# A change to a kernel

A Trainium2 kernel in raw Bass. Each change is traced through the code before it is run; then its result is given, and at the end why.

## The inputs

From the reference program:

~~~python
kernel_name = 'mk_gnn_resnorm_d2_gnn_r8_7d9b43'
_drawn_inputs = setup_inputs
def setup_inputs(seed: int=0):
    np.random.seed(seed)
    _w = jnp.asarray
    def _rec_inputs():
        import jax
        import jax.numpy as jnp
        _gk = jax.random.key(seed)
        x = 0.0001712 + 1 * jax.random.normal(jax.random.fold_in(_gk, 1), (12500, 16), jnp.float32)
        src = jax.random.randint(jax.random.fold_in(_gk, 2), (400000,), 0, 12500, jnp.int32)
        dst = jax.random.randint(jax.random.fold_in(_gk, 3), (400000,), 0, 12500, jnp.int32)
        _o = jnp.argsort(dst, stable=True)
        src = src[_o]
        dst = dst[_o]
        return (x, src, dst)
    x, src, dst = _rec_inputs()
    def _L0_gnn_setup():
        import jax, jax.numpy as jnp
        import numpy as np
        STALK_DIM = 16
        N_NODES = 6250
        N_EDGES = 50000
        HIDDEN = 64
        key = jax.random.key(seed)
        k1, k2, k3, k4 = jax.random.split(key, 4)
        d = STALK_DIM
        x = jax.random.normal(k1, (N_NODES, d), dtype=jnp.float32)
        edge_index = jax.random.randint(k2, (2, N_EDGES), 0, N_NODES, dtype=jnp.int64)
        W1 = jax.random.normal(k3, (HIDDEN, 2 * d), dtype=jnp.float32) * (1.0 / np.sqrt(2 * d))
        b1 = jnp.zeros((HIDDEN,), dtype=jnp.float32)
        W2 = jax.random.normal(k4, (d, HIDDEN), dtype=jnp.float32) * (1.0 / np.sqrt(HIDDEN))
        b2 = jnp.zeros((d,), dtype=jnp.float32)
        return {'x': x, 'edge_index': edge_index, 'W1': W1, 'b1': b1, 'W2': W2, 'b2': b2}
    _L0_gnn_all = _L0_gnn_setup()
    _L0_gnn_in = {k: v for k, v in _L0_gnn_all.items() if k in ('W1', 'b1', 'W2', 'b2')}
    del _L0_gnn_all
    def _L1_gnn_setup():
        import jax, jax.numpy as jnp
        import numpy as np
        key = jax.random.key(seed)
        k1, k2, k3, k4 = jax.random.split(key, 4)
        N, E, D = (12500, 400000, 16)
        x = jax.random.normal(k1, (N, D), dtype=jnp.float32)
        edge_index = jax.random.randint(k2, (2, E), 0, N, dtype=jnp.int64)
        s = 1.0 / np.sqrt(D)
        W1 = jax.random.normal(k3, (D, 16), dtype=jnp.float32) * s
        b1 = jnp.zeros((16,), dtype=jnp.float32)
        W2 = jax.random.normal(k4, (16, 16), dtype=jnp.float32) * s
        b2 = jnp.zeros((16,), dtype=jnp.float32)
        return {'x': x, 'edge_index': edge_index, 'W1': W1, 'b1': b1, 'W2': W2, 'b2': b2}
    _L1_gnn_all = _L1_gnn_setup()
    _L1_gnn_in = {k: v for k, v in _L1_gnn_all.items() if k in ('W1', 'b1', 'W2', 'b2')}
    del _L1_gnn_all
    return {'x': x, 'src': src, 'dst': dst, 'L0_gnn_W1': _L0_gnn_in['W1'], 'L0_gnn_b1': _L0_gnn_in['b1'], 'L0_gnn_W2': _L0_gnn_in['W2'], 'L0_gnn_b2': _L0_gnn_in['b2'], 'L1_gnn_W1': _L1_gnn_in['W1'], 'L1_gnn_b1': _L1_gnn_in['b1'], 'L1_gnn_W2': _L1_gnn_in['W2'], 'L1_gnn_b2': _L1_gnn_in['b2']}
def setup_inputs(seed=0):
    import zlib
    import numpy as np
    out = dict(_drawn_inputs(seed))
    spreads = {'L0_gnn_b1': (0.0, 0.8),
     'L0_gnn_b2': (0.0, 0.53),
     'L1_gnn_b1': (0.0, 0.1),
     'L1_gnn_b2': (0.0, 0.1)}
    factors = {}
    for name, (base, spread) in spreads.items():
        noise = np.random.default_rng([zlib.crc32(name.encode()), seed]).standard_normal(out[name].shape)
        drawn = base * np.exp(spread * noise) if base else spread * noise
        out[name] = jnp.asarray(drawn.astype(out[name].dtype))
    for name, factor in factors.items():
        out[name] = (out[name] * factor).astype(out[name].dtype)
    return out
~~~

## The kernel

This version passes the check below. Parts that the changes do not touch are left out, as marked.

~~~python
import numpy as np
import concourse.bass as bass
import concourse.mybir as mybir
from contextlib import ExitStack
def ceil_div(a, b):
    return -(-a // b)
def gnn_kernel(nc, x, src, dst, mlp_w1, mlp_b1, mlp_w2, mlp_b2, gcn_w1, gcn_b1, gcn_w2, gcn_b2, out):
    F32, I32, BF16, F16 = mybir.dt.float32, mybir.dt.int32, mybir.dt.bfloat16, mybir.dt.float16
    ALU, ACT, AX = mybir.AluOpType, mybir.ActivationFunctionType, mybir.AxisListType
    P = 128
    N, D = x.shape
    E = src.shape[0]
    HID = mlp_w1.shape[0]
    EP = E // P
    T = 25
    GROUPS = EP // T
    SLOTS = 4
    STEP = T * SLOTS
    ITERS = GROUPS // SLOTS
    TP = 8
    TD = T - TP
    QUAD, QUADS, PAIRS = 4, TP // 4, TP // 2
    CHUNK = EP // 25
    assert EP * P == E and GROUPS * T == EP and ITERS * SLOTS + 1 == GROUPS
    assert 2 * HID == P and 2 * D == 32 and EP % 25 == 0
    BANKS = 2
    BATCH = 5
    BATCHES = T // BATCH
    BANK = 512
    SUBS = ceil_div(T, BANK // P)
    PARTS = [range(j * T // SUBS, (j + 1) * T // SUBS) for j in range(SUBS)]
    assert all(len(c) * P <= BANK for c in PARTS)
    NB = ceil_div(N, P)
    PER = P // D
    NG = ceil_div(NB, PER)
    NBP = NG * PER
    NPAD = NB * P
    TAIL = N - (NB - 1) * P
    KT = PER
    NQ = NBP // KT
    R = D + 1
    COPIES = BATCH
    SKIP = 1 << 14
    FAR = 1 << 20
    assert SKIP >= NPAD and FAR >= E
    LN_EPS, DEG_MIN, NORM_MIN = 1e-5, 1e-5, 1e-24
    ctx = ExitStack()
    with ctx:
        ctx.enter_context(nc.allow_non_contiguous_dma(reason="small transposed weights"))
        def sb(name, shape, dt=F32):
            return ctx.enter_context(nc.sbuf_tensor(name, shape, dt))
        def sem(name):
            return ctx.enter_context(nc.semaphore(name))
        def sems(name):
            return [sem(f"{name}{k}") for k in range(SLOTS)]
        def dram(name, shape):
            return nc.dram_tensor(name, shape, F32, kind="Internal").ap()
# ... lines 58 to 61 left out
        src_sums = [dram(f"src_sum{c}", [NPAD, D]) for c in range(COPIES)]
# ... lines 63 to 72 left out
        HOT_WORDS = QUADS * KT * QUAD * P // 2
        early = sb("early", [P, HOT_WORDS])
        hot = early[:, :].bitcast(BF16).rearrange("p (q c e) -> p q c e", q=QUADS, c=KT)
        zeros = early[:, 0:CHUNK * R]
        iota_lo = early[:, CHUNK * R + 1:CHUNK * R + 1 + P * T // 2].bitcast(BF16).rearrange("p (j t) -> p j t", t=T)
        assert CHUNK * R + 1 + P * T // 2 <= HOT_WORDS
        low_row = sb("low_row", [P, QUAD * P], F16)
        parts = sb("parts", [P, KT, 3, NQ * R], BF16)
        picked_sb = sb("picked_sb", [P, 2 * NQ * R])
        ident_h = sb("ident_h", [P, P], F16)
        slot_id = sb("slot_id", [P, KT])
        high_id = sb("high_id", [P, NQ], F16)
        iota_f = sb("iota_f", [P, P])
        ident = sb("ident", [P, P])
        before = sb("before", [P, P])
# ... lines 88 to 97 left out
        gcn_b = [sb(f"gcn_b{l}", [P, D]) for l in (1, 2)]
        WORDS = 2 * EP + T * P + T * NB + 64
        shared = sb("shared", [P, WORDS])
        half = shared[:, :].bitcast(BF16)
        lohi = [[half[:, (2 * e + h) * EP:(2 * e + h + 1) * EP] for h in range(2)] for e in range(2)]
        hot_at = 4 * EP
        hot_lo = [half[:, hot_at + e * P * T:hot_at + (e + 1) * P * T].rearrange("p (j t) -> p j t", t=T)
                  for e in range(2)]
        hot_at += 2 * P * T
        hot_hi = [half[:, hot_at + e * NB * T:hot_at + (e + 1) * NB * T].rearrange("p (j t) -> p j t", t=T)
                  for e in range(2)]
        split_i = shared[:, 2 * EP:3 * EP].bitcast(I32)
        same = shared[:, 0:T * P].bitcast(BF16).rearrange("p (b t e) -> p b t e", b=2, e=P)
        at = T * P
        pairs = []
# ... lines 113 to 120 left out
        PW = (0, R, R + D, R + 2 * D)
# ... lines 122 to 138 left out
        xsd = sb("xsd", [P, SLOTS, T, 2 * R])
        first_tab = sb("first_tab", [P, R])
        xd_in = sb("xd_in", [P, SLOTS, T, R])
        rows = xd_in[:, :, :, :].rearrange("p k t c -> p (k t c)")[:, 0:SLOTS * T * D].rearrange(
            "p (k t c) -> p k t c", k=SLOTS, t=T)
        xt = sb("xt", [2 * D, BANK])
        hid = sb("hid", [P, BANK])
        node_x = sb("node_x", [P, NBP, D])
        node_tab = sb("node_tab", [P, NBP, R + 1])
        node_t = node_tab[:, :, :].rearrange("p h c -> p (h c)")[:, 0:NBP * D].rearrange("p (h c) -> p h c", c=D)
        agg = sb("agg", [P, NB, D])
        wide_tmp = sb("wide_tmp", [P, NBP * R])
        tmp = wide_tmp[:, 0:NB * D].rearrange("p (h c) -> p h c", c=D)
        node_h = sb("node_h", [P, NBP, D])
        cnt = sb("cnt", [P, 2, NB])
        start = sb("start", [P, NB])
        total = sb("total", [P, NB])
        start_i = sb("start_i", [P, NB], I32)
        end_i = sb("end_i", [P, NB], I32)
        has_in = sb("has_in", [P, NB])
# ... lines 159 to 164 left out
        ps = ctx.enter_context(nc.psum_tensor("ps", [P, 8 * BANK], F32))
        ps_xt = ps[0:2 * D, 0:BANK]
        ps_eq = ps[:, BANK:2 * BANK].rearrange("p (t e) -> p t e", e=P)
        ps_h = ps[:, 2 * BANK:3 * BANK]
        ps_mg = ps[:, 3 * BANK:3 * BANK + T * R].rearrange("p (t c) -> p t c", c=R)
        ps_v = ps[:, 4 * BANK:4 * BANK + T * 2 * D].rearrange("p (t c) -> p t c", c=2 * D)
        ps_low = ps[:, 3 * BANK:4 * BANK]
        ps_pair = [ps[:, (6 + b) * BANK:(7 + b) * BANK] for b in range(BANKS)]
        assert T * R <= BANK and T * 2 * D <= 2 * BANK and 2 * NQ * R <= BANK and QUAD * P == BANK
        ps_cnt = [ps[:, e * BANK:e * BANK + NB] for e in range(2)]
        ps_pre, ps_tot = ps[:, 2 * BANK:2 * BANK + NB], ps[:, 3 * BANK:3 * BANK + NB]
        ps_span = ps[:, 0:NB * D]
        ps_nt = ps[:, 0:NG * P]
        ps_nh = ps[:, 4 * BANK:4 * BANK + NG * P]
        edges_cleared, edges_loaded = sem("edges_cleared"), sem("edges_loaded")
        weights_cleared, weights_loaded = sem("weights_cleared"), sem("weights_loaded")
        node_cleared, node_loaded = sem("node_cleared"), sem("node_loaded")
        zeros_ready, dram_cleared = sem("zeros_ready"), sem("dram_cleared")
        consts_ready, pool_made = sem("consts_ready"), sem("pool_made")
        hot_ready, hot_free, counted = sem("hot_ready"), sem("hot_free"), sem("counted")
        prefix_in, prefix_out = sem("prefix_in"), sem("prefix_out")
        sqrt_in, sqrt_out = sem("sqrt_in"), sem("sqrt_out")
        table_ready = [sem(f"table_ready{l}") for l in range(3)]
        table_stored = [sem(f"table_stored{l}") for l in range(3)]
        starts_put, first_row = sem("starts_put"), sem("first_row")
        xd_loaded, xd_spread = sems("xd_loaded"), sem("xd_spread")
        idx_ready = [sem(f"idx_ready{l}") for l in range(3)]
# ... lines 192 to 218 left out
        xd_v = xd_rows.rearrange("(p t) c -> p t c", p=P)
# ... lines 220 to 222 left out
        def _(sp):
            sp.wait_ge(edges_cleared, 1)
            sp.dma_start(src_i[:, 0:EP], src_v).then_inc(edges_loaded, 16)
            sp.dma_start(dst_i, dst_v).then_inc(edges_loaded, 16)
            sp.dma_start(prev_last[1:P, :], dst_v[0:P - 1, EP - 1:EP]).then_inc(edges_loaded, 16)
            sp.dma_start(next_first[0:P - 1, :], dst_v[1:P, 0:1]).then_inc(edges_loaded, 16)
            sp.wait_ge(node_cleared, 1)
            sp.dma_start(node_x[:, 0:NB - 1, :], x[0:(NB - 1) * P, :].rearrange(by_lo, l=P)).then_inc(node_loaded, 16)
            sp.dma_start(node_x[0:TAIL, NB - 1, :], x[(NB - 1) * P:N, :]).then_inc(node_loaded, 16)
            sp.wait_ge(table_ready[0], 1)
            sp.dma_start(table0.rearrange(by_lo, l=P), node_tab[:, 0:NB, 0:R]).then_inc(table_stored[0], 16)
            sp.wait_ge(starts_put, 16 * NB)
            for k in range(SLOTS):
                sp.dma_start(xd_in[:, k], xd_v[:, k * T:(k + 1) * T, :]).then_inc(xd_loaded[k], 16)
                sp.sem_inc(sums_stored[0][k], 16)
            def load_rows(i, k):
                sp.wait_ge(xd_spread, i * SLOTS + (k + 1))
                sp.dma_start(xd_in[:, k], xd_v[:, bass.ds(i * STEP + (STEP + k * T), T), :]).then_inc(xd_loaded[k], 16)
            def store_sums(l, i, k):
                sp.wait_ge(sums_ready[l], i * SLOTS + (k + 1))
                sp.dma_start(runsum_v[l][:, bass.ds(i * STEP + k * T, T), :], sums[:, k]).then_inc(sums_stored[l][k], 16)
            with sp.Fori(0, ITERS - 1) as i:
                for k in range(SLOTS):
                    load_rows(i, k)
                    store_sums(0, i, k)
            load_rows(ITERS - 1, 0)
            for k in range(SLOTS):
                store_sums(0, ITERS - 1, k)
            store_sums(0, ITERS, 0)
            sp.wait_ge(merged_ready, GROUPS + 1)
            for b in range(SLOTS):
                sp.wait_ge(scattered[b], 16 * T * (ITERS + (b == 0)))
            for c in range(COPIES):
                sp.dma_start(acc_in[c], src_sums[c].rearrange(by_lo, l=P)).then_inc(acc_loaded, 16)
            for l in (1, 2):
                sp.wait_ge(table_ready[l], 1)
                sp.dma_start(tables[l - 1].rearrange(by_lo, l=P), node_t[:, 0:NB, :]).then_inc(table_stored[l], 16)
                for k in range(SLOTS):
                    sp.sem_inc(sums_stored[l][k], 16)
                with sp.Fori(0, ITERS) as i:
                    for k in range(SLOTS):
                        store_sums(l, i, k)
                store_sums(l, ITERS, 0)
            sp.wait_ge(out_ready, 1)
            sp.dma_start(out[0:(NB - 1) * P, :].rearrange(by_lo, l=P), agg[:, 0:NB - 1, :]).then_inc(out_stored, 16)
            sp.dma_start(out[(NB - 1) * P:N, :], agg[0:TAIL, NB - 1, :]).then_inc(out_stored, 16)
            sp.wait_ge(out_stored, 32)
        @block.gpsimd
        def _(pool):
            pool.memset(ident[:, :], 0.0).then_inc(pool_made, 1)
            pool.memset(before[:, :], 1.0).then_inc(pool_made, 1)
            pool.iota(iota_lo[:, :, :], pattern=[[1, P], [0, T]], base=0, channel_multiplier=0,
                      allow_small_or_imprecise_dtypes=True)
            pool.iota(iota_f[:, :], pattern=[[1, P]], base=0, channel_multiplier=0,
                      allow_small_or_imprecise_dtypes=True)
            pool.iota(slot_id[:, :], pattern=[[P, KT]], base=0, channel_multiplier=1,
                      allow_small_or_imprecise_dtypes=True)
            pool.iota(high_id[:, :], pattern=[[KT * P, NQ]], base=0, channel_multiplier=0,
                      allow_small_or_imprecise_dtypes=True)
            pool.iota(pow_i[:, :], pattern=[[0, 1]], base=127 + 63, channel_multiplier=-1)
            pool.wait_ge(pool_made, 2)
            pool.affine_select(out=ident[:, :], in_=ident[:, :], compare_op=ALU.not_equal, fill=1.0,
                               base=0, pattern=[[-1, P]], channel_multiplier=1)
            pool.affine_select(out=before[:, :], in_=before[:, :], compare_op=ALU.is_gt, fill=0.0,
                               base=0, pattern=[[1, P]], channel_multiplier=-1).then_inc(consts_ready, 1)
            def hold(semaphore, value):
                pool.wait_ge(semaphore, value)
                pool.sem_inc(pool_turn, 1)
            def gather(into, table, index):
                return pool.indirect_dma_start(out=into, out_offset=None, in_=table,
                                               in_offset=bass.IndirectOffsetOnAxis(index, 0))
            pool.wait_ge(table_stored[0], 16)
            pool.wait_ge(dram_cleared, 16 * (EP // CHUNK + COPIES))
            for h in range(NB):
                pool.indirect_dma_start(
                    out=xd_rows, out_offset=bass.IndirectOffsetOnAxis(start_i[:, h:h + 1], 0),
                    in_=node_tab[:, h, 1:R + 1], in_offset=None, bounds_check=E - 1, oob_is_err=False,
                ).then_inc(starts_put, 16)
            gather(first_tab[:, :], table0, first_i[:, :]).then_inc(first_row, 16)
            def gather_sources(k, j):
                for t in range(j * TD // BATCHES, (j + 1) * TD // BATCHES):
                    gather(xsd[:, k, t, 0:R], table0, idx[:, k, t:t + 1]).then_inc(gathered[0][k], 16)
            def scatter_messages(k, j):
                for t in range(j * BATCH, (j + 1) * BATCH):
                    pool.indirect_dma_start(
                        out=src_sums[t % COPIES], out_offset=bass.IndirectOffsetOnAxis(put_i[:, k, t:t + 1], 0),
                        in_=merged[:, k, t, :], in_offset=None, bounds_check=NPAD - 1, oob_is_err=False,
                        compute_op=ALU.add).then_inc(scattered[k], 16)
            LAG = SLOTS - 1
            def scatter_batch(i, b, j):
                if j == 0:
                    hold(merged_ready, i * SLOTS + (b + 2))
                    if b > 0:
                        hold(scattered[b - 1], i * (16 * T) + 16 * T)
                    elif not isinstance(i, int) or i > 0:
                        hold(scattered[SLOTS - 1], i * (16 * T))
                else:
                    hold(scattered[b], i * (16 * T) + 16 * BATCH * j)
                scatter_messages(b, j)
            for k in range(LAG):
                pool.wait_ge(idx_ready[0], k + 1)
                for j in range(BATCHES):
                    gather_sources(k, j)
            def gather_and_scatter(i, k, b_i, b):
                hold(idx_ready[0], i * SLOTS + (k + 1))
                for j in range(BATCHES):
                    gather_sources(k, j)
                    scatter_batch(b_i, b, j)
# ... lines 331 to 339 left out
            def gather_ends(l):
                for k in range(SLOTS):
                    pool.wait_ge(sums_stored[l][k], 16 * (ITERS + 1 + (k == 0)))
                for h in range(NB):
                    gather(agg[:, h, :], runsums[l], end_i[:, h:h + 1]).then_inc(ends_got[l], 16)
            gather_ends(0)
            for l in (1, 2):
                pool.wait_ge(table_stored[l], 16)
                def gather_rows(i, k):
                    hold(idx_ready[l], i * SLOTS + (k + 1))
                    for t in range(TD):
                        gather(rows[:, k, t, :], tables[l - 1], idx[:, k, t:t + 1]).then_inc(gathered[l][k], 16)
# ... lines 352 to 357 left out
        def _(act):
            act.wait_ge(weights_cleared, 1)
            w1_t = mlp_w1.rearrange("o f -> f o")
            w2_t = mlp_w2.rearrange("o f -> f o")
            n = 0
            for to, of in (
# ... lines 364 to 369 left out
                *((gcn_w[l][b * D:(b + 1) * D, b * D:(b + 1) * D], w)
                  for l, w in enumerate((gcn_w1, gcn_w2)) for b in range(PER)),
            ):
                act.dma_start(to, of).then_inc(weights_loaded, 16)
                n += 1
            assert n == 11 + 2 * PER
            act.wait_ge(zeros_ready, 1)
            for c in range(0, EP, CHUNK):
                act.dma_start(xd_v[:, c:c + CHUNK, :], zeros.rearrange("p (t c) -> p t c", c=R)).then_inc(dram_cleared, 16)
            for c in range(COPIES):
                act.dma_start(src_sums[c].rearrange("(p h) c -> p (h c)", p=P), zeros[:, 0:NB * D]).then_inc(dram_cleared, 16)
            def root(n):
                act.wait_ge(sqrt_in, n)
                act.activation(st[1][:, :], st[0][:, :], ACT.Sqrt).then_inc(sqrt_out, 1)
            root(1)
            root(2)
            act.wait_ge(weights_loaded, 16 * (11 + 2 * PER))
            def copy_low(l, n):
                act.wait_ge(low_ready[l], n)
                act.activation(low_row[:, :], ps_low, ACT.Copy).then_inc(low_copied[l], 1)
            def turn(g, second, first):
                for j, cols in enumerate(PARTS):
                    w = len(cols) * P
                    act.wait_ge(xt_ready, g * SUBS + (j + 1))
                    act.activation(xt[:, 0:w], ps_xt[:, 0:w], ACT.Copy).then_inc(xt_copied, 1)
                    if j == 1 and second:
                        copy_low(0, g * QUADS + 2 * QUADS)
                    if j == SUBS - 1 and first:
                        copy_low(0, g * QUADS + (2 * QUADS + 1))
                    act.wait_ge(h_ready, g * SUBS + (j + 1))
                    act.activation(hid[:, 0:w], ps_h[:, 0:w], ACT.Relu, bias=b1c[:, :]).then_inc(h_done, 1)
            for n in range(QUADS + 1):
                copy_low(0, n + 1)
# ... lines 403 to 407 left out
            for l in (1, 2):
                act.wait_ge(nt_ready, l)
                for c in range(0, NG * P, BANK):
                    e = min(c + BANK, NG * P)
                    last = act.activation(node_xt[:, c:e], ps_nt[:, c:e], ACT.Copy)
                last.then_inc(nt_copied, 1)
                with act.Fori(0, GROUPS * QUADS + 1) as n:
                    copy_low(l, n + 1)
                act.wait_ge(tanh_in, l)
                act.activation(node_h[:, 0:NB, :], agg[:, :, :], ACT.Tanh).then_inc(tanh_out, 1)
            root(4)
        @block.tensor
        def _(pe):
            pe.wait_ge(zeros_ready, 1)
            for e in range(2):
                nc.tensor.matmul(ps_cnt[e], zeros[:, 0:P], zeros[:, 0:NB], start=True, stop=False)
            with pe.Fori(0, GROUPS) as i:
                for e in range(2):
                    pe.wait_ge(hot_ready, i * 2 + (e + 1))
                    for t in range(T):
                        last = nc.tensor.matmul(ps_cnt[e], hot_lo[e][:, :, t], hot_hi[e][:, :, t], start=False, stop=False)
                    last.then_inc(hot_free, 1)
            for e in range(2):
                last = nc.tensor.matmul(ps_cnt[e], zeros[:, 0:P], zeros[:, 0:NB], start=False, stop=True)
            last.then_inc(counted, 1)
            pe.wait_ge(consts_ready, 1)
            pe.wait_ge(prefix_in, 1)
            nc.tensor.matmul(ps_pre, before[:, :], cnt[:, 1, :], start=True, stop=True)
            nc.tensor.matmul(ps_tot, ones[:, :], cnt[:, 1, :], start=True, stop=True).then_inc(prefix_out, 1)
            pe.wait_ge(weights_loaded, 16 * (11 + 2 * PER))
            def spread_low(l, k, q):
                for u in range(QUAD):
                    t = TD + q * QUAD + u
                    last = nc.tensor.matmul(ps_low[:, u * P:(u + 1) * P], low_s[:, k, t:t + 1].to_broadcast([P, P]),
                                            ident_h[:, :], start=True, stop=True)
                last.then_inc(low_ready[l], 1)
            def gather_column(l, w, u, bank):
                q, c0, at = u // QUAD, u % QUAD * P, u % 2 * NQ * w
                for c in range(KT):
                    for part in range(3):
                        last = nc.tensor.matmul(ps_pair[bank][:, at:at + NQ * w], hot[:, q, c, c0:c0 + P],
                                                parts[:, c, part, 0:NQ * w],
                                                start=c == part == 0, stop=c == KT - 1 and part == 2)
                if u % 2:
                    last.then_inc(pair_ready[l], 1)
            def count(i, k, per, more):
                return i * (SLOTS * per) + (k * per + more)
            def merge(i, k):
                pe.wait_ge(msgs_ready, count(i, k, 1, 1))
                for t in range(T):
                    for part in range(3):
                        w = R if part == 0 else D
                        last = nc.tensor.matmul(ps_mg[:, t, 0:w], same[:, k % 2, t, :], msg_parts[:, t, PW[part]:PW[part] + w],
                                                start=part == 0, stop=part == 2)
                last.then_inc(merge_ready, 1)
            def turn(i, k, merges=True, nexts=2):
                s = k % SLOTS
                columns = {0: (0,), 1: (1,), 2: (2,), 3: (3,), 4: (4, 5), 5: (6,), 6: (7,)}
# ... lines 466 to 468 left out
                def reflections(j):
                    pe.wait_ge(h_done, count(i, k, SUBS, j + 1))
                    if j == 0:
                        pe.wait_ge(v_free, count(i, k, 1, 1))
                    for u, t in enumerate(PARTS[j]):
                        last = nc.tensor.matmul(ps_v[:, t, :], hid[:, u * P:(u + 1) * P], w2c[:, :], start=True, stop=True)
                    if j == SUBS - 1:
                        last.then_inc(v_ready, 1)
                for j, cols in enumerate(PARTS):
# ... lines 478 to 503 left out
                    w = len(cols) * P
                    nc.tensor.matmul(ps_h[:, 0:w], w1c[:, :], xt[:, 0:w], start=True, stop=True).then_inc(h_ready, 1)
                reflections(SUBS - 1)
                pe.wait_ge(same_ready, count(i, k, SUBS, SUBS))
                if merges:
                    if nexts > 1:
                        pe.wait_ge(low_copied[0], count(i, k, QUADS, 2 * QUADS + 1))
                    else:
                        pe.wait_ge(low_copied[0], GROUPS * QUADS)
                    merge(i, k - 1)
            pe.wait_ge(parts_ready[0], 1)
# ... lines 515 to 533 left out
            def spans(l):
                pe.wait_ge(span_in[l], 1)
                flat = tmp[:, :, :].rearrange("p h c -> p (h c)")
                for c in range(0, NB * D, BANK):
                    e = min(c + BANK, NB * D)
                    last = nc.tensor.matmul(ps_span[:, c:e], last_lo[:, :], flat[:, c:e], start=True, stop=True)
                last.then_inc(span_out[l], 1)
            spans(0)
            for l in (1, 2):
# ... lines 543 to 552 left out
                def gather_group(i, k):
                    for q in range(QUADS):
                        pe.wait_ge(slot_hot[l], count(i, k, QUADS, q + 1))
                        if q == QUADS - 1:
                            pe.wait_ge(idx_ready[l], count(i, k, 1, 2))
                            spread_low(l, (k + 1) % SLOTS, 0)
                        else:
                            spread_low(l, k, q + 1)
                        for u in range(q * QUAD, (q + 1) * QUAD):
                            if u % 2 == 0:
                                pe.wait_ge(pair_free[l], count(i, k, PAIRS, u // 2 + 1))
                            gather_column(l, D, u, u // 2 % BANKS)
# ... lines 565 to 570 left out
                gather_group(ITERS, 0)
                pe.wait_ge(low_copied[l], GROUPS * QUADS + 1)
                spans(l)
        @block.vector
        def _(dve):
# ... lines 576 to 578 left out
            def step(ins):
                done[0] += 1
                ins.then_inc(dve_done, 1)
                dve.wait_ge(dve_done, base[0] + done[0])
            v.memset(prev_last[:, :], -1)
            v.memset(src_i[:, EP:], 0)
# ... lines 585 to 591 left out
            v.memset(node_x[:, :, :], 0.0).then_inc(node_cleared, 1)
            v.memset(zeros, 0.0).then_inc(zeros_ready, 1)
            v.memset(ones[:, :], 1.0)
            v.memset(node_tab[:, :, :], 0.0)
            step(v.memset(node_h[:, :, :], 0.0))
            dve.wait_ge(consts_ready, 1)
            v.tensor_copy(ident_h[:, :], ident[:, :])
            step(v.tensor_scalar(pow2_i[:, :], pow_i[:, :], 23, None, ALU.logical_shift_left))
# ... lines 600 to 606 left out
            v.tensor_tensor(keep[:, 1:EP], dst_i[:, 1:EP], dst_i[:, 0:EP - 1], ALU.is_equal)
            v.tensor_tensor(keep[:, 0:1], dst_i[:, 0:1], prev_last[:, :], ALU.is_equal)
            v.tensor_tensor(runs_on[:, :], dst_i[:, EP - 1:EP], next_first[:, :], ALU.is_equal)
            v.tensor_copy(first_i[:, :], dst_i[:, 0:1])
            v.tensor_scalar(last_lohi_i[:, 0:1], dst_i[:, EP - 1:EP], P - 1, None, ALU.bitwise_and)
            step(v.tensor_scalar(last_lohi_i[:, 1:2], dst_i[:, EP - 1:EP], P.bit_length() - 1, None, ALU.arith_shift_right))
            step(v.tensor_copy(last_lohi[:, :], last_lohi_i[:, :]))
            v.tensor_scalar(last_lo[:, :], iota_f[:, :], last_lohi[:, 0:1], None, ALU.is_equal)
            step(v.tensor_scalar(last_hi[:, :], iota_f[:, 0:NB], last_lohi[:, 1:2], None, ALU.is_equal))
            def one_hots(e, col):
                lo = lohi[e][0][:, bass.ds(col, T)].unsqueeze(1)
                hi = lohi[e][1][:, bass.ds(col, T)].unsqueeze(1)
                v.tensor_tensor(hot_lo[e], lo.to_broadcast([P, P, T]), iota_lo, ALU.is_equal)
                v.tensor_tensor(hot_hi[e], hi.to_broadcast([P, NB, T]), iota_lo[:, 0:NB, :], ALU.is_equal).then_inc(hot_ready, 1)
            for e in range(2):
                one_hots(e, 0)
            with dve.Fori(1, GROUPS) as i:
                for e in range(2):
                    dve.wait_ge(hot_free, i * 2 + (e - 1))
                    one_hots(e, i * T)
            dve.wait_ge(counted, 1)
            for e in range(2):
                last = v.tensor_copy(cnt[:, e, :], ps_cnt[e])
            step(last)
            def rsqrt(n, to, arg):
                dve.wait_ge(sqrt_out, n)
                step(v.reciprocal(st[2][:, :], st[1][:, :]))
                step(v.tensor_tensor(st[3][:, :], st[2][:, :], st[2][:, :], ALU.mult))
                step(v.tensor_tensor(st[3][:, :], st[3][:, :], arg, ALU.mult))
                step(v.tensor_scalar(st[3][:, :], st[3][:, :], -0.5, 1.5, ALU.mult, ALU.add))
                step(v.tensor_tensor(to, st[2][:, :], st[3][:, :], ALU.mult))
            step(v.tensor_tensor(st[0][:, :], cnt[:, 0, :], cnt[:, 1, :], ALU.add))
            v.tensor_scalar(st[0][:, :], st[0][:, :], DEG_MIN, None, ALU.max).then_inc(sqrt_in, 1)
            dve.wait_ge(sqrt_in, 1)
            rsqrt(1, dis[:, :], st[0][:, :])
            v.tensor_scalar(st[0][:, :], cnt[:, 1, :], 1.0, None, ALU.add).then_inc(sqrt_in, 1)
            dve.wait_ge(sqrt_in, 2)
            rsqrt(2, dinv[:, :], st[0][:, :])
            v.tensor_scalar(has_in[:, :], cnt[:, 1, :], 0.0, None, ALU.is_gt).then_inc(prefix_in, 1)
            dve.wait_ge(prefix_out, 1)
            step(v.tensor_copy(st[0][:, :], ps_tot))
# ... lines 648 to 657 left out
            v.tensor_copy(node_tab[:, 0:NB, R:R + 1], dis[:, :].unsqueeze(2))
            v.tensor_copy(node_tab[:, 0:NB, 0:1], dis[:, :].unsqueeze(2)).then_inc(table_ready[0], 1)
            step(v.tensor_scalar(split_i, src_i[:, 0:EP], KT * P - 1, None, ALU.bitwise_and))
            step(v.tensor_copy(low_h[:, 0:EP], split_i))
            step(v.tensor_tensor(high_h[:, 0:EP], src_i[:, 0:EP], split_i, ALU.subtract))
            def split_table(l, table, w):
# ... lines 664 to 674 left out
                dve.wait_ge(parts_ready[l], 1)
            def stage(l, k, col):
                if l == 0:
                    v.tensor_copy(src_f[:, k, :], src_i[:, bass.ds(col, T)])
                v.tensor_copy(keep_s[:, k, :], keep[:, bass.ds(col, T)])
                v.tensor_copy(low_s[:, k, :], low_h[:, bass.ds(col, T)])
                step(v.tensor_copy(high_s[:, k, :], high_h[:, bass.ds(col, T)]))
                v.tensor_tensor(high_hot[:, k, :, :], high_s[:, k, TD:].unsqueeze(2).to_broadcast([P, TP, NQ]),
                                high_id[:, :].unsqueeze(1).to_broadcast([P, TP, NQ]), ALU.is_equal)
                v.tensor_copy(idx[:, k, :], src_i[:, bass.ds(col, T)]).then_inc(idx_ready[l], 1)
            def count(i, k, per, more):
                return i * (SLOTS * per) + (k * per + more)
            def hot_rows(l, i, k, q):
                dve.wait_ge(low_copied[l], count(i, k, QUADS, q + 1))
                for c in range(KT):
                    last = v.tensor_scalar(hot[:, q, c, :], low_row[:, :], slot_id[:, c:c + 1], None, ALU.is_equal)
                last.then_inc(slot_hot[l], 1)
            def pick(l, w, i, k, pair, bank, to):
                s = k % SLOTS
                prods = picked_sb[:, 0:2 * NQ * w].rearrange("p (t b c) -> p t b c", t=2, c=w)
                dve.wait_ge(pair_ready[l], count(i, k, PAIRS, pair + 1))
                v.tensor_tensor(prods, ps_pair[bank][:, 0:2 * NQ * w].rearrange("p (t b c) -> p t b c", t=2, c=w),
                                high_hot[:, s, 2 * pair:2 * pair + 2, :].unsqueeze(3).to_broadcast([P, 2, NQ, w]),
                                ALU.mult).then_inc(pair_free[l], 1)
                dve.wait_ge(pair_free[l], count(i, k, PAIRS, pair + 1 + BANKS))
                v.tensor_reduce(to, prods.rearrange("p t b c -> p t c b"), AX.X, ALU.add).then_inc(picked[l], 1)
                dve.wait_ge(picked[l], count(i, k, PAIRS, pair + 1))
            def running_sums(l, i, k, values):
                s = k % SLOTS
                dve.wait_ge(sums_stored[l][s], (i + k // SLOTS) * 16 + 16)
                for c in range(D):
                    last = v.tensor_tensor_scan(sums[:, s, :, c], keep_s[:, s, :], values(c),
                                                sums[:, (s - 1) % SLOTS, T - 1, c:c + 1], ALU.mult, ALU.add)
                last.then_inc(sums_ready[l], 1)
                dve.wait_ge(sums_ready[l], count(i, k, 1, 1))
            def start_pass(l):
                step(v.memset(sums[:, SLOTS - 1, T - 1, :], 0.0))
                for k in range(SLOTS):
                    stage(l, k, k * T)
                dve.wait_ge(idx_ready[l], SLOTS)
                dve.sem_inc(pair_free[l], BANKS)
            split_table(0, node_tab[:, :, 0:R], R)
            step(v.tensor_copy(msg_parts[:, :, D], pow2.to_broadcast([P, T])))
            dve.sem_inc(v_free, 1)
            dve.sem_inc(merged_ready, 1)
            start_pass(0)
            dve.wait_ge(weights_loaded, 16 * (11 + 2 * PER))
            dve.wait_ge(first_row, 16)
            v.tensor_copy(xsd[:, SLOTS - 1, T - 1, R:R + D], first_tab[:, 1:R])
            step(v.tensor_copy(xsd[:, SLOTS - 1, T - 1, R + D:2 * R], first_tab[:, 0:1]))
            def spread_rows(i, k):
                s = k % SLOTS
                dve.wait_ge(xd_loaded[s], (i + k // SLOTS) * 16 + 16)
                for c in range(R):
                    last = v.tensor_tensor_scan(xsd[:, s, :, R + c], keep_s[:, s, :], xd_in[:, s, :, c],
                                                xsd[:, (s - 1) % SLOTS, T - 1, R + c:R + c + 1], ALU.mult, ALU.add)
                last.then_inc(xd_spread, 1)
                dve.wait_ge(xd_spread, count(i, k, 1, 1))
            def equal_sources(i, k, j):
                s, part = k % SLOTS, PARTS[j]
                cols, w = slice(part.start, part.stop), len(part)
                dve.wait_ge(row_ready, count(i, k, SUBS, j + 1))
                v.tensor_tensor(same[:, k % 2, cols, :], ps_eq[:, 0:w, :],
                                src_f[:, s, cols].unsqueeze(2).to_broadcast([P, w, P]), ALU.is_equal).then_inc(same_ready, 1)
            def pick_rows(i, k, pair):
                t = TD + 2 * pair
                pick(0, R, i, k, pair, pair % BANKS, xsd[:, k % SLOTS, t:t + 2, 0:R])
            def turn(i, k, nexts=3):
                g1 = count(i, k, 1, 1)
                wide = [P, T, 2, D]
                def equal(j):
                    if nexts > 0:
                        equal_sources(i, k + 1, j)
                def hot(q):
                    if nexts > 1:
                        hot_rows(0, i, k + 2, q)
                def pick(pair):
                    if nexts > 1:
                        pick_rows(i, k + 2, pair)
                dve.wait_ge(v_ready, g1)
                v.tensor_tensor(refl.rearrange("p t s c -> p t (s c)"), ps_v,
                                b2c[:, :].unsqueeze(1).to_broadcast([P, T, 2 * D]), ALU.add).then_inc(v_free, 1)
                dve.wait_ge(v_free, count(i, k, 1, 2))
                step(v.tensor_tensor(prod, refl, refl, ALU.mult))
# ... lines 759 to 802 left out
                    hot_rows(0, i, k + 3, 0)
                dve.wait_ge(merge_ready, g1)
                step(v.tensor_scalar(late, ps_mg[:, :, D], lead_max[:, :], float(SKIP), ALU.is_gt, ALU.mult))
                step(v.tensor_tensor(put_i[:, k % SLOTS, :], late, src_f[:, k % SLOTS, :], ALU.add))
                v.tensor_copy(merged[:, k % SLOTS, :, :], ps_mg[:, :, 0:D]).then_inc(merged_ready, 1)
                stage(0, k % SLOTS, i * STEP + (STEP + k * T))
            spread_rows(0, 0)
            spread_rows(0, 1)
            for q in range(QUADS):
                hot_rows(0, 0, 0, q)
                pick_rows(0, 0, 2 * q)
                pick_rows(0, 0, 2 * q + 1)
            hot_rows(0, 0, 1, 0)
            for j in range(SUBS):
                equal_sources(0, 0, j)
                if j in (1, 3, 4, 6):
                    pick_rows(0, 1, (1, 3, 4, 6).index(j))
                if j == 2:
                    hot_rows(0, 0, 1, 1)
            hot_rows(0, 0, 2, 0)
            LINKS = 22
            before_loop = done[0]
            with dve.Fori(0, ITERS - 1) as i:
                done[0], base[0] = 0, i * (LINKS * SLOTS) + before_loop
                for k in range(SLOTS):
# ... lines 828 to 832 left out
            def node_sums(l):
                step(v.tensor_scalar(last_row[:, :], sums[:, (GROUPS - 1) % SLOTS, T - 1, :], runs_on[:, :], None, ALU.mult))
                v.tensor_tensor(tmp[:, :, :], last_hi[:, :].unsqueeze(2).to_broadcast([P, NB, D]),
                                last_row[:, :].unsqueeze(1).to_broadcast([P, NB, D]), ALU.mult).then_inc(span_in[l], 1)
                dve.wait_ge(ends_got[l], 16 * NB)
                step(v.tensor_tensor(agg[:, :, :], agg[:, :, :], has_in[:, :].unsqueeze(2).to_broadcast([P, NB, D]), ALU.mult))
                dve.wait_ge(span_out[l], 1)
                step(v.tensor_tensor(agg[:, :, :], agg[:, :, :], ps_span.rearrange("p (h c) -> p h c", c=D), ALU.add))
            def per_node(a):
                return a[:, :].unsqueeze(2).to_broadcast([P, NB, D])
            def layernorm(n, to, a):
                step(v.tensor_reduce(st[0][:, :], a, AX.X, ALU.add))
                step(v.tensor_scalar(st[0][:, :], st[0][:, :], 1.0 / D, None, ALU.mult))
                step(v.tensor_tensor(a, a, per_node(st[0]), ALU.subtract))
                step(v.tensor_tensor(tmp[:, :, :], a, a, ALU.mult))
                step(v.tensor_reduce(st[0][:, :], tmp[:, :, :], AX.X, ALU.add))
                v.tensor_scalar(st[0][:, :], st[0][:, :], 1.0 / D, LN_EPS, ALU.mult, ALU.add).then_inc(sqrt_in, 1)
                dve.wait_ge(sqrt_in, n)
                rsqrt(n, st[3][:, :], st[0][:, :])
                return v.tensor_tensor(to, a, per_node(st[3]), ALU.mult)
            node_sums(0)
            dve.wait_ge(acc_loaded, 16 * COPIES)
            for c in range(COPIES):
                step(v.tensor_tensor(agg[:, :, :], agg[:, :, :], acc_in[c], ALU.add))
# ... lines 857 to 862 left out
            for l in (1, 2):
# ... lines 864 to 872 left out
                def turn(i, k):
                    to = rows[:, k, TD:, :]
                    pick(l, D, i, k, 0, 0, to[:, 0:2, :])
                    hot_rows(l, i, k, 1)
                    pick(l, D, i, k, 1, 1, to[:, 2:4, :])
                    pick(l, D, i, k, 2, 0, to[:, 4:6, :])
                    hot_rows(l, i, k + 1, 0)
                    pick(l, D, i, k, 3, 1, to[:, 6:8, :])
                    dve.wait_ge(gathered[l][k], i * (16 * TD) + 16 * TD)
                    running_sums(l, i, k, lambda c: rows[:, k, :, c])
                    stage(l, k, i * STEP + (STEP + k * T))
# ... lines 884 to 895 left out
                v.tensor_tensor(agg[:, :, :], agg[:, :, :], gcn_b[l - 1][:, :].unsqueeze(1).to_broadcast([P, NB, D]),
                                ALU.add).then_inc(tanh_in, 1)
                dve.wait_ge(tanh_out, l)
                if l == 1:
# ... lines 900 to 902 left out
_INS = ['x', 'src', 'dst', 'L0_gnn_W1', 'L0_gnn_b1', 'L0_gnn_W2', 'L0_gnn_b2',
        'L1_gnn_W1', 'L1_gnn_b1', 'L1_gnn_W2', 'L1_gnn_b2']
def kernel(**inputs):
# ... lines 906 to 911 left out
    for name in _INS:
        a = _np.ascontiguousarray(inputs[name])
        arrays[f"in_{name}_dram"] = a
        args.append(nc.dram_tensor(f"in_{name}_dram", a.shape, _mybir.dt.from_np(a.dtype), kind="ExternalInput").ap())
    args.append(nc.dram_tensor("out_0_dram", inputs["x"].shape, _mybir.dt.float32, kind="ExternalOutput").ap())
# ... lines 917 to 920 left out
~~~

## The check

Each version is built for the chip and then run in the instruction-level simulator with its race detector on. The run must end, and the outputs must be finite and agree with the reference within bounds. A version can fail by a data race, a semaphore race, a deadlock, NaN or inf, wrong values, a read of memory that it has not written, or a refusal by the build. The simulator fills memory that was never written with NaN and refuses most reads of bytes that still belong to an earlier tile.

## Change 1, to the kernel above

~~~diff
--- before.py
+++ after.py
@@ -19,6 +19,8 @@
     ITERS = GROUPS // SLOTS
     TP = 8
     TD = T - TP
+    TS = 11
+    TH = T - TS
     QUAD, QUADS, PAIRS = 4, TP // 4, TP // 2
     CHUNK = EP // 25
     assert EP * P == E and GROUPS * T == EP and ITERS * SLOTS + 1 == GROUPS
@@ -76,6 +78,8 @@
         zeros = early[:, 0:CHUNK * R]
         iota_lo = early[:, CHUNK * R + 1:CHUNK * R + 1 + P * T // 2].bitcast(BF16).rearrange("p (j t) -> p j t", t=T)
         assert CHUNK * R + 1 + P * T // 2 <= HOT_WORDS
+        step_at = [sb(f"step_at{e}", [P, TS]) for e in range(2)]
+        differ = sb("differ", [P, P])
         low_row = sb("low_row", [P, QUAD * P], F16)
         parts = sb("parts", [P, KT, 3, NQ * R], BF16)
         picked_sb = sb("picked_sb", [P, 2 * NQ * R])
@@ -101,8 +105,10 @@
         half = shared[:, :].bitcast(BF16)
         lohi = [[half[:, (2 * e + h) * EP:(2 * e + h + 1) * EP] for h in range(2)] for e in range(2)]
         hot_at = 4 * EP
-        hot_lo = [half[:, hot_at + e * P * T:hot_at + (e + 1) * P * T].rearrange("p (j t) -> p j t", t=T)
+        hot_lo = [half[:, hot_at + e * P * T:hot_at + e * P * T + P * TH].rearrange("p (j t) -> p j t", t=TH)
                   for e in range(2)]
+        step_lo = [half[:, hot_at + e * P * T + P * TH:hot_at + (e + 1) * P * T].rearrange("p (t j) -> p t j", j=P)
+                   for e in range(2)]
         hot_at += 2 * P * T
         hot_hi = [half[:, hot_at + e * NB * T:hot_at + (e + 1) * NB * T].rearrange("p (j t) -> p j t", t=T)
                   for e in range(2)]
@@ -149,6 +155,7 @@
         agg = sb("agg", [P, NB, D])
         wide_tmp = sb("wide_tmp", [P, NBP * R])
         tmp = wide_tmp[:, 0:NB * D].rearrange("p (h c) -> p h c", c=D)
+        cum = wide_tmp[:, 0:2 * NB]
         node_h = sb("node_h", [P, NBP, D])
         cnt = sb("cnt", [P, 2, NB])
         start = sb("start", [P, NB])
@@ -171,7 +178,8 @@
         ps_low = ps[:, 3 * BANK:4 * BANK]
         ps_pair = [ps[:, (6 + b) * BANK:(7 + b) * BANK] for b in range(BANKS)]
         assert T * R <= BANK and T * 2 * D <= 2 * BANK and 2 * NQ * R <= BANK and QUAD * P == BANK
-        ps_cnt = [ps[:, e * BANK:e * BANK + NB] for e in range(2)]
+        ps_cnt = [ps[:, e * BANK:e * BANK + 2 * NB] for e in range(2)]
+        ps_dif = ps[:, 2 * BANK:2 * BANK + 2 * NB]
         ps_pre, ps_tot = ps[:, 2 * BANK:2 * BANK + NB], ps[:, 3 * BANK:3 * BANK + NB]
         ps_span = ps[:, 0:NB * D]
         ps_nt = ps[:, 0:NG * P]
@@ -182,6 +190,8 @@
         zeros_ready, dram_cleared = sem("zeros_ready"), sem("dram_cleared")
         consts_ready, pool_made = sem("consts_ready"), sem("pool_made")
         hot_ready, hot_free, counted = sem("hot_ready"), sem("hot_free"), sem("counted")
+        step_at_ready, steps_ready = sem("step_at_ready"), sem("steps_ready")
+        cum_ready, differed = sem("cum_ready"), sem("differed")
         prefix_in, prefix_out = sem("prefix_in"), sem("prefix_out")
         sqrt_in, sqrt_out = sem("sqrt_in"), sem("sqrt_out")
         table_ready = [sem(f"table_ready{l}") for l in range(3)]
@@ -229,6 +239,11 @@
             sp.wait_ge(node_cleared, 1)
             sp.dma_start(node_x[:, 0:NB - 1, :], x[0:(NB - 1) * P, :].rearrange(by_lo, l=P)).then_inc(node_loaded, 16)
             sp.dma_start(node_x[0:TAIL, NB - 1, :], x[(NB - 1) * P:N, :]).then_inc(node_loaded, 16)
+            sp.wait_ge(zeros_ready, 1)
+            for c in range(0, EP, CHUNK):
+                sp.dma_start(xd_v[:, c:c + CHUNK, :], zeros.rearrange("p (t c) -> p t c", c=R)).then_inc(dram_cleared, 16)
+            for c in range(COPIES):
+                sp.dma_start(src_sums[c].rearrange("(p h) c -> p (h c)", p=P), zeros[:, 0:NB * D]).then_inc(dram_cleared, 16)
             sp.wait_ge(table_ready[0], 1)
             sp.dma_start(table0.rearrange(by_lo, l=P), node_tab[:, 0:NB, 0:R]).then_inc(table_stored[0], 16)
             sp.wait_ge(starts_put, 16 * NB)
@@ -271,6 +286,7 @@
         def _(pool):
             pool.memset(ident[:, :], 0.0).then_inc(pool_made, 1)
             pool.memset(before[:, :], 1.0).then_inc(pool_made, 1)
+            pool.memset(differ[:, :], 0.0).then_inc(pool_made, 1)
             pool.iota(iota_lo[:, :, :], pattern=[[1, P], [0, T]], base=0, channel_multiplier=0,
                       allow_small_or_imprecise_dtypes=True)
             pool.iota(iota_f[:, :], pattern=[[1, P]], base=0, channel_multiplier=0,
@@ -280,11 +296,16 @@
             pool.iota(high_id[:, :], pattern=[[KT * P, NQ]], base=0, channel_multiplier=0,
                       allow_small_or_imprecise_dtypes=True)
             pool.iota(pow_i[:, :], pattern=[[0, 1]], base=127 + 63, channel_multiplier=-1)
-            pool.wait_ge(pool_made, 2)
+            pool.wait_ge(pool_made, 3)
             pool.affine_select(out=ident[:, :], in_=ident[:, :], compare_op=ALU.not_equal, fill=1.0,
                                base=0, pattern=[[-1, P]], channel_multiplier=1)
             pool.affine_select(out=before[:, :], in_=before[:, :], compare_op=ALU.is_gt, fill=0.0,
-                               base=0, pattern=[[1, P]], channel_multiplier=-1).then_inc(consts_ready, 1)
+                               base=0, pattern=[[1, P]], channel_multiplier=-1)
+            for n, (base, fill) in enumerate(((0, 1.0), (1, -1.0), (1 - P, 1.0))):
+                pool.affine_select(out=differ[:, :], in_=differ[:, :], compare_op=ALU.not_equal, fill=fill,
+                                   base=base, pattern=[[-1, P]], channel_multiplier=1).then_inc(pool_made, 1)
+                pool.wait_ge(pool_made, 4 + n)
+            pool.sem_inc(consts_ready, 1)
             def hold(semaphore, value):
                 pool.wait_ge(semaphore, value)
                 pool.sem_inc(pool_turn, 1)
@@ -373,11 +394,13 @@
                 act.dma_start(to, of).then_inc(weights_loaded, 16)
                 n += 1
             assert n == 11 + 2 * PER
-            act.wait_ge(zeros_ready, 1)
-            for c in range(0, EP, CHUNK):
-                act.dma_start(xd_v[:, c:c + CHUNK, :], zeros.rearrange("p (t c) -> p t c", c=R)).then_inc(dram_cleared, 16)
-            for c in range(COPIES):
-                act.dma_start(src_sums[c].rearrange("(p h) c -> p (h c)", p=P), zeros[:, 0:NB * D]).then_inc(dram_cleared, 16)
+            act.wait_ge(consts_ready, 1)
+            with act.Fori(0, GROUPS) as i:
+                for e in range(2):
+                    act.wait_ge(step_at_ready, i * 2 + (e + 1))
+                    for t in range(TS):
+                        last = act.activation(step_lo[e][:, t, :], iota_f[:, :], ACT.Sign, bias=step_at[e][:, t:t + 1])
+                    last.then_inc(steps_ready, 1)
             def root(n):
                 act.wait_ge(sqrt_in, n)
                 act.activation(st[1][:, :], st[0][:, :], ACT.Sqrt).then_inc(sqrt_out, 1)
@@ -420,17 +443,23 @@
         def _(pe):
             pe.wait_ge(zeros_ready, 1)
             for e in range(2):
-                nc.tensor.matmul(ps_cnt[e], zeros[:, 0:P], zeros[:, 0:NB], start=True, stop=False)
+                nc.tensor.matmul(ps_cnt[e], zeros[:, 0:P], zeros[:, 0:2 * NB], start=True, stop=False)
             with pe.Fori(0, GROUPS) as i:
                 for e in range(2):
                     pe.wait_ge(hot_ready, i * 2 + (e + 1))
-                    for t in range(T):
-                        last = nc.tensor.matmul(ps_cnt[e], hot_lo[e][:, :, t], hot_hi[e][:, :, t], start=False, stop=False)
+                    for t in range(TH):
+                        nc.tensor.matmul(ps_cnt[e][:, 0:NB], hot_lo[e][:, :, t], hot_hi[e][:, :, t], start=False, stop=False)
+                    pe.wait_ge(steps_ready, i * 2 + (e + 1))
+                    for t in range(TS):
+                        last = nc.tensor.matmul(ps_cnt[e][:, NB:2 * NB], step_lo[e][:, t, :], hot_hi[e][:, :, TH + t],
+                                                start=False, stop=False)
                     last.then_inc(hot_free, 1)
             for e in range(2):
-                last = nc.tensor.matmul(ps_cnt[e], zeros[:, 0:P], zeros[:, 0:NB], start=False, stop=True)
+                last = nc.tensor.matmul(ps_cnt[e], zeros[:, 0:P], zeros[:, 0:2 * NB], start=False, stop=True)
             last.then_inc(counted, 1)
             pe.wait_ge(consts_ready, 1)
+            pe.wait_ge(cum_ready, 1)
+            nc.tensor.matmul(ps_dif, differ[:, :], cum, start=True, stop=True).then_inc(differed, 1)
             pe.wait_ge(prefix_in, 1)
             nc.tensor.matmul(ps_pre, before[:, :], cnt[:, 1, :], start=True, stop=True)
             nc.tensor.matmul(ps_tot, ones[:, :], cnt[:, 1, :], start=True, stop=True).then_inc(prefix_out, 1)
@@ -614,9 +643,11 @@
             v.tensor_scalar(last_lo[:, :], iota_f[:, :], last_lohi[:, 0:1], None, ALU.is_equal)
             step(v.tensor_scalar(last_hi[:, :], iota_f[:, 0:NB], last_lohi[:, 1:2], None, ALU.is_equal))
             def one_hots(e, col):
-                lo = lohi[e][0][:, bass.ds(col, T)].unsqueeze(1)
+                v.tensor_scalar(step_at[e][:, :], lohi[e][0][:, bass.ds(col + TH, TS)], -1.0, 0.5, ALU.mult,
+                                ALU.add).then_inc(step_at_ready, 1)
+                lo = lohi[e][0][:, bass.ds(col, TH)].unsqueeze(1)
                 hi = lohi[e][1][:, bass.ds(col, T)].unsqueeze(1)
-                v.tensor_tensor(hot_lo[e], lo.to_broadcast([P, P, T]), iota_lo, ALU.is_equal)
+                v.tensor_tensor(hot_lo[e], lo.to_broadcast([P, P, TH]), iota_lo[:, :, 0:TH], ALU.is_equal)
                 v.tensor_tensor(hot_hi[e], hi.to_broadcast([P, NB, T]), iota_lo[:, 0:NB, :], ALU.is_equal).then_inc(hot_ready, 1)
             for e in range(2):
                 one_hots(e, 0)
@@ -626,8 +657,13 @@
                     one_hots(e, i * T)
             dve.wait_ge(counted, 1)
             for e in range(2):
-                last = v.tensor_copy(cnt[:, e, :], ps_cnt[e])
-            step(last)
+                v.tensor_copy(cnt[:, e, :], ps_cnt[e][:, 0:NB])
+                last = v.tensor_copy(cum[:, e * NB:(e + 1) * NB], ps_cnt[e][:, NB:2 * NB])
+            last.then_inc(cum_ready, 1)
+            dve.wait_ge(differed, 1)
+            wide = cum.rearrange("p (e h) -> p e h", e=2)
+            step(v.tensor_scalar(wide, ps_dif.rearrange("p (e h) -> p e h", e=2), 0.5, None, ALU.mult))
+            step(v.tensor_tensor(cnt[:, :, :], cnt[:, :, :], wide, ALU.add))
             def rsqrt(n, to, arg):
                 dve.wait_ge(sqrt_out, n)
                 step(v.reciprocal(st[2][:, :], st[1][:, :]))
@@ -719,9 +755,6 @@
             dve.sem_inc(merged_ready, 1)
             start_pass(0)
             dve.wait_ge(weights_loaded, 16 * (11 + 2 * PER))
-            dve.wait_ge(first_row, 16)
-            v.tensor_copy(xsd[:, SLOTS - 1, T - 1, R:R + D], first_tab[:, 1:R])
-            step(v.tensor_copy(xsd[:, SLOTS - 1, T - 1, R + D:2 * R], first_tab[:, 0:1]))
             def spread_rows(i, k):
                 s = k % SLOTS
                 dve.wait_ge(xd_loaded[s], (i + k // SLOTS) * 16 + 16)
@@ -806,13 +839,17 @@
                 step(v.tensor_tensor(put_i[:, k % SLOTS, :], late, src_f[:, k % SLOTS, :], ALU.add))
                 v.tensor_copy(merged[:, k % SLOTS, :, :], ps_mg[:, :, 0:D]).then_inc(merged_ready, 1)
                 stage(0, k % SLOTS, i * STEP + (STEP + k * T))
-            spread_rows(0, 0)
-            spread_rows(0, 1)
+            dve.wait_ge(dram_cleared, 16 * (EP // CHUNK + COPIES))
             for q in range(QUADS):
                 hot_rows(0, 0, 0, q)
                 pick_rows(0, 0, 2 * q)
                 pick_rows(0, 0, 2 * q + 1)
             hot_rows(0, 0, 1, 0)
+            dve.wait_ge(first_row, 16)
+            v.tensor_copy(xsd[:, SLOTS - 1, T - 1, R:R + D], first_tab[:, 1:R])
+            step(v.tensor_copy(xsd[:, SLOTS - 1, T - 1, R + D:2 * R], first_tab[:, 0:1]))
+            spread_rows(0, 0)
+            spread_rows(0, 1)
             for j in range(SUBS):
                 equal_sources(0, 0, j)
                 if j in (1, 3, 4, 6):
~~~

### Trace

1. Hunks in order.
- Constants `TS = 11`, `TH = 14`.
- New SBUF: `step_at[e]` [128, 11], `differ` [128, 128].
- `hot_lo[e]` shrinks to 14 columns; `step_lo[e]` takes the rest of its old bytes.
- `cum` aliases the first 196 words of `wide_tmp`.
- `ps_cnt` widens to 196 columns in banks 0 and 1; `ps_dif` lies in bank 2.
- Four semaphores are added.
- DRAM clearing moves from `act` to `sp`.
- Pool builds `differ`; `consts_ready` becomes a `sem_inc`.
- ACT gains a Sign loop.
- PE splits its counting matmuls and adds the `differ` matmul.
- DVE writes `step_at`, copies `cum` and corrects `cnt`.
- The `first_row` block and two `spread_rows` move behind the first picks; a `dram_cleared` wait is added.

2. Sizes: NB = 98, EP = 3125, GROUPS = 125, ITERS = 31, NBP = 104. `hot_lo[e]` holds 128*14 = 1792 bf16 elements and `step_lo[e]` 128*11 = 1408, together 3200 = P*T, the old span. They are disjoint and `hot_hi` does not move. `cum` needs 196 of 1768 words. SBUF grows by 88 + 512 bytes per partition before padding, which is small; the total cannot be formed from the printed lines. Nor can the full semaphore count.

3. Is the arithmetic right? ACT computes Sign(j + 0.5 - lo): +1 for j >= lo, -1 for j < lo, never 0. `lo` is an integer in 0..127, exact in bf16, and `step_at` is fp32. The matmul gives C[j,h] = (#lo <= j) - (#lo > j) for edges whose high part is h. For j >= 1 the count is (C[j] - C[j-1])/2. For j = 0 it is (C[0] + C[127])/2, since C[127] is the total.

4. `differ` is used as lhsT, so out[m] = sum over k of differ[k,m]*C[k]. The select expression is base + p - j, with the fill where it equals zero. Base 0 puts +1 at p = j; base 1 puts -1 at p = j-1; base -127 puts +1 at p = 127, j = 0. That is exactly the matrix of step 3. The factor 0.5 is applied afterwards, and the values are small integers. Columns: step t uses `lohi` column col+14+t and `hot_hi` column TH+t, the same edge. The 14 plus 11 columns cover each group of 25 once.

5. Pool ordering. Three memsets raise `pool_made` to 3, and the wait takes 3. The selects on `differ` raise it to 4, 5 and 6, each waited before the next select reads `differ`. Is `sem_inc(consts_ready)` too early, as a sequencer instruction? It follows `pool.wait_ge(pool_made, 6)`. The Trainium skill's GPSIMD page says completion needs all eight cores, and each core reaches its share of the next instruction only after finishing its own current share. The completed last select therefore covers `before`, `ident` and the iotas too. ACT's read of `iota_f` follows `act.wait_ge(consts_ready, 1)`.

6. Counting handshake, group 0: DVE writes `step_at[0]` (ready 1), `hot_lo[0]` and `hot_hi[0]` (`hot_ready` 1), then the same for e = 1. ACT waits 1 and then 2, raising `steps_ready` to 1 and 2. PE waits `hot_ready` 1, runs 14 matmuls, waits `steps_ready` 1, runs 11, then raises `hot_free` to 1.

7. Group 1: DVE waits `hot_free` >= 1 for e = 0 and >= 2 for e = 1. Could it overwrite `step_at[0]` while ACT still reads it? `hot_free` 1 follows `steps_ready` 1, attached to ACT's last activation. Could ACT overwrite `step_lo[0]` under PE? ACT's wait for `step_at_ready` 3 is met by DVE only after `hot_free` 1. Group 60 uses waits 119 and 120 in DVE, and 121 and 122 in ACT. Group 124 ends with `step_at_ready`, `steps_ready` and `hot_free` at 250. The waits match the increments; no cycle appears, as DVE needs only the previous group.

8. PSUM. The opening matmul with `start=True` covers columns 0:196, so both halves have zeros and set bits before any `start=False` matmul. Both halves stay in one 2 KiB bank, and no second start falls inside the group. DVE reads after `counted`. PE then writes `ps_dif` in bank 2 after `cum_ready`. DVE reads it after `differed` and waits through `step`; only later does it raise `prefix_in`, which gates `ps_pre` in the same bank.

9. Removing `step(last)`: are the copies into `cnt` visible to the later add? The last DVE copy raises `cum_ready`, PE waits for it, and DVE waits `differed`. VectorE is strict FIFO by the skill's TensorE page, so the chain covers all four copies. The scaled write of `ps_dif` into `cum` follows PE's read, and the add follows its own `step`. No printed line has `wide_tmp` live across this interval.

10. Operands: Sign reads SBUF fp32 with a [128, 1] fp32 bias and writes SBUF bf16; `step_lo[e][:, t, :]` is contiguous. The `tensor_scalar` on `ps_dif` has one PSUM input. The fp32 `differ` matmul has 196 output columns. The skill's precision table lists sign at a 1 ULP budget, so ±1 is expected.

11. DRAM clearing now runs on SP after `zeros_ready`. It issues 25 + 5 DMAs, giving 480. Pool still waits `16 * (EP // CHUNK + COPIES)` = 480 before scattering to `xd_rows`; source scatters come later. SP's table store follows without needing these DMAs awaited. SP's wait needs only an early DVE memset.

12. `hot` aliases `zeros`. Formerly the first `hot_rows` came after `spread_rows`, whose `xd_loaded` wait implied clearing was complete. That implication has moved away. Does DVE now overwrite bytes DMAs still read? `dve.wait_ge(dram_cleared, 480)` stands directly before the first `hot_rows` and takes the full count. PE's reads of `zeros` ended before `counted`.

13. Moved `first_row` block: `pick_rows(0, 0, ...)` writes only columns 0:R of rows 17 to 24 in slot 0; spreading writes columns R:2R. The seed in slot 3 is still copied, and stepped, before `spread_rows(0, 0)`. `done[0]` still counts the moved block's step before `before_loop`. Part of PE's prologue is left out, so an early wait there for `xd_spread` cannot be excluded; the printed lines show no such wait ahead of the first row copies. `first_row` and `xd_loaded` themselves depend on SP and Pool work that needs no pick from DVE.

14. Weighing: no fault was found. The riskiest new access is the first `hot_rows` write over `zeros`, closed by `dve.wait_ge(dram_cleared, 16 * (EP // CHUNK + COPIES))`. Next is ACT's reuse of `step_lo`, closed by `hot_free` through `step_at_ready`. The remaining doubt is the hidden PE prologue. The forecast is a pass.

Verdict before the run: it passes the check (chance of passing: 87 in 100).

### Result

The version passed the check.

## Why change 1 passed

A near version failed with a data race:

~~~text
RaceCondition: Single-core race (core 0)
WRITE(early) without proper synchronization with prior op READ(early) that updates dram_cleared to 400, but this WRITE only waited on dram_cleared >= 0. The prior op is SDMA packets on HWDGE queue of SP (qSPDynamicHW) engines 0,1,2,3,4,5,6,7,8,9,10,11,12,13,14,15 (#30 on engine 0).
Prior Instruction I-85 :  SP DMACopy out=[dt.float32@xd_rows_set+51000:[[53125, 128], [1, 2125]]] in=[dt.float32@early_set:[[4096, 128], [1, 2125]]] queue=qSPDynamicHW mode=Copy oob_is_err=True cce_op=AluOpType.bypass single_packet=False ant_dge_precooked=True  update:S[dram_cleared]+=16
[cut]
~~~

From that version to this one:

~~~diff
--- before.py
+++ after.py
@@ -840,4 +840,5 @@
                 v.tensor_copy(merged[:, k % SLOTS, :, :], ps_mg[:, :, 0:D]).then_inc(merged_ready, 1)
                 stage(0, k % SLOTS, i * STEP + (STEP + k * T))
+            dve.wait_ge(dram_cleared, 16 * (EP // CHUNK + COPIES))
             for q in range(QUADS):
                 hot_rows(0, 0, 0, q)
~~~

Moving the `first_row` wait and `spread_rows(0, 0)` behind the first picks took away a protection nobody wrote down. `hot` and `zeros` are both views of `early`. The clearing DMAs read words 0 to 2124 (125 * 17) of it, or 0 to 1567 for `src_sums`. `hot_rows(0, 0, 0, 0)` writes words 0 to 2047.

In the kernel before the change, `dve.wait_ge(first_row, 16)` and `spread_rows` came first. Pool issues the `first_tab` gather, which raises `first_row`, only after `dram_cleared` reaches 480. The `xd_loaded` wait followed SP's wait on `starts_put`, and Pool scatters only after the same 480. With that order gone, only `dve.wait_ge(dram_cleared, 16 * (EP // CHUNK + COPIES))`, standing directly before the loop, orders the write. It asks for 16 * 30 = 480, so all 30 DMAs have landed.

The near version lacks exactly that line. Its message names a WRITE of `early` that "only waited on dram_cleared >= 0", against I-85 on SP. I-85 updates the semaphore to 400 and writes at offset 51000 = 24 * 2125, so it is the 25th and last clearing of `xd_rows`. The writer is not named; `hot_rows` is likely.

The code gives the aliasing. The Trainium skill's DMA page gives the rule: only the full semaphore count means that a transfer is over.

The trace in hindsight. The forecast was right. Step 12 decided it: it found the alias, the protection that had moved away, and the 480 wait that replaces it. It named only the `xd_loaded` wait; the moved `first_row` wait had implied the clearing too. Step 13 rested partly on the left-out PE prologue. Its doubt about an early `xd_spread` wait is settled by the run, which ended. Step 2 left the SBUF and semaphore totals unformed; the build accepted both. The simulator pass agrees with the values argued in steps 3, 4 and 10. Steps 6, 7 and 9 let the increment on the last ACT or DVE instruction cover the earlier ones; step 9 cites strict FIFO for it, which is a queue order. Whether that holds on a chip is not run.

To carry over. When a block that waits is moved later past a write to an aliased buffer, trace which DMA reads its wait had covered through other engines. Check that a wait for the full count of those reads now stands before the write.
